# A change to a kernel

A Trainium2 kernel in raw Bass. Each change is traced through the code before it is run; then its result is given, and at the end why.

## The inputs

From the reference program:

~~~python
kernel_name = 'mk_decoder_preln_d1_seqx_r8_2b5367'
~~~

The reference program's inputs, by name, type and shape:

~~~text
x: float32 [16, 64, 512]
ctx_4096: float32 [16, 64, 512]
mask_1x1xSxS2_ff0: float32 [1, 1, 64, 64]
L0_xattn_Wq: float32 [4096, 512]
L0_xattn_Wk: float32 [1024, 512]
L0_xattn_Wv: float32 [1024, 512]
L0_xattn_Wo: float32 [512, 4096]
L0_xattn_q_norm_w: float32 [128]
L0_xattn_k_norm_w: float32 [128]
L0_ffn_gate_w: float32 [16, 512]
L0_ffn_bias: float32 [16]
L0_ffn_Wg: float32 [16, 256, 512]
L0_ffn_Wu: float32 [16, 256, 512]
L0_ffn_Wd: float32 [16, 512, 256]
L0_ffn_Sg: float32 [256, 512]
L0_ffn_Su: float32 [256, 512]
L0_ffn_Sd: float32 [512, 256]
~~~

## The kernel

This version passes the check below. Parts that the changes do not touch are left out, as marked.

~~~python
from contextlib import ExitStack
import concourse.bass as bass
from concourse import mybir
F32 = mybir.dt.float32
F16 = mybir.dt.float16
I32 = mybir.dt.int32
ALU = mybir.AluOpType
ACT = mybir.ActivationFunctionType
AX = mybir.AxisListType
P = 128
B, S, D = 16, 64, 512
T = B * S
NT = T // P
KC = D // P
H, G, HD = 32, 8, 128
HG = H // G
E, I = 16, 256
TOPK = 4
SHARED = E
IC = I // P
SW = 112
TS = 2 * SW
TILES = (T * TOPK + E * (TS - 1)) // TS
NS = 2 * TILES
NTK = NT * TOPK
NJT = -(-T // TS)
# ... lines 27 to 29 left out
WS = 64.0
# ... lines 31 to 34 left out
BANK = 512
def ev(i, per, j):
    return i * per + (j + 1)
def decoder_kernel(nc, x_half, ctx_t, mask, wq, wkv, wo, qk_norm, gate_t, bias, wgu, wd, h_rows, out):
    with ExitStack() as ctx:
        def sb(name, shape, dt=F32):
            return ctx.enter_context(nc.sbuf_tensor(name, shape, dt))
        def sem(name):
            return ctx.enter_context(nc.semaphore(name))
        ps = ctx.enter_context(nc.psum_tensor("ps", [P, 8, BANK], F32))
# ... lines 45 to 47 left out
        ones = sb("ones", [P, P], F16)
# ... lines 49 to 51 left out
        norm_sb = sb("norm_sb", [P, 2])
        wqk = sb("wqk", [P, 1])
        gate_st = sb("gate_st", [P, KC, E])
# ... lines 55 to 61 stand in the diff
        mean = sb("mean", [P, B])
        lnvar = sb("lnvar", [P, B])
        rstd = sb("rstd", [P, B])
# ... lines 65 to 67 left out
        x_res = sb("x_res", [P, NT, D])
# ... lines 69 to 75 left out
        reg_b = sb("reg_b", [P, 4096])
        reg_c = sb("reg_c", [P, 4096])
        xh = reg_x[:, :].rearrange("p (n l) -> p n l", n=B)
# ... lines 79 to 98 left out
        wq_hi = sb("wq_hi", [P, KC, BANK], F16)
        wq_lo = sb("wq_lo", [P, KC, BANK], F16)
# ... lines 101 to 103 left out
        wo_st = sb("wo_st", [P, HG, D])
        wo_hi = sb("wo_hi", [P, HG, D], F16)
        wo_lo = sb("wo_lo", [P, HG, D], F16)
# ... lines 107 to 111 left out
        rk = sb("rk", [P, 2, BANK])
# ... lines 113 to 119 left out
        rowinv = sb("rowinv", [P, 4, 8])
        def flat(buf):
# ... lines 122 to 128 stand in the diff
        z_lo = reg_a[:, 1024:2048].bitcast(F16).rearrange("p (c t) -> p c t", c=IC)
# ... lines 130 to 135 stand in the diff
            return [region[:, col + i * words:col + (i + 1) * words].bitcast(dt) if dt != F32 else
                    region[:, col + i * words:col + (i + 1) * words] for i in range(2)]
        tz_hi = [w.rearrange("p (c s) -> p c s", c=IC) for w in pair(reg_b, 0, IC * TS, F16)]
        tz_lo = [w.rearrange("p (c s) -> p c s", c=IC) for w in pair(reg_b, IC * TS, IC * TS, F16)]
        tsilu, tz32 = (w.rearrange("p (c s) -> p c s", c=IC) for w in pair(reg_b, 2 * IC * TS, IC * TS))
# ... lines 141 to 144 left out
        score = sb("score", [P, NT, E])
        left = sb("left", [P, NT, E])
        top8 = sb("top8", [P, NT, 8])
        sel = sb("sel", [P, NT, E], F16)
        wsum = sb("wsum", [P, NT])
        cw = sb("cw", [P, NT, E])
        below = sb("below", [P, P], F16)
        row_no = sb("row_no", [P, 1])
        count_up = sb("count_up", [P, P])
        count16 = sb("count16", [P, P], F16)
        tile_steps = sb("tile_steps", [P, NJT])
        hi_steps = sb("hi_steps", [P, HI8])
        lo_steps = sb("lo_steps", [P, HI8 - 1])
# ... lines 158 to 164 stand in the diff
        eid = sb("eid", [P, TILES])
        eid_int = sb("eid_int", [P, TILES], I32)
        def carve(buf, *widths):
            ends = [sum(widths[:i]) for i in range(len(widths) + 1)]
            return [flat(buf)[:, i:j] for i, j in zip(ends, ends[1:])]
        tile_cmp, steps_cmp, key, key8 = carve(sq32, TILES * E, NTK * HI8, NT * E, NT * 8)
        tile_cmp = tile_cmp.rearrange("p (n e) -> p n e", e=E)
# ... lines 172 to 179 stand in the diff
        to_row = sb("to_row", [P, NS], I32)
        from_now = sb("from_now", [P, 2, 2], I32)
# ... lines 182 to 184 left out
        x_in = [sem(f"x_in{j}") for j in range(4)]
        ctx_in, mask_in, small_in = sem("ctx_in"), sem("mask_in"), sem("small_in")
        wq_in, wkv_in, wo_in = sem("wq_in"), sem("wkv_in"), sem("wo_in")
        wgu_in = [sem(f"wgu_in{i}") for i in range(2)]
        wd_in = [sem(f"wd_in{i}") for i in range(2)]
        zeroed, consts, dve_consts = sem("zeroed"), sem("consts"), sem("dve_consts")
        chain = sem("chain")
        ctx_hi_done, ctx_split = sem("ctx_hi_done"), sem("ctx_split")
# ... lines 193 to 198 left out
        msg, x1_done, x1_moved = sem("msg"), sem("x1_done"), sem("x1_moved")
        h_done, hT_ps, hT_hi_done, hT_split = sem("h_done"), sem("hT_ps"), sem("hT_hi_done"), sem("hT_split")
        wq_hi_done, wq_split = sem("wq_hi_done"), sem("wq_split")
        wkv_hi_done, wkv_split = sem("wkv_hi_done"), sem("wkv_split")
        wo_hi_done, wo_split = sem("wo_hi_done"), sem("wo_split")
        s_ps, q_ps, k_ps, v_ps = sem("s_ps"), sem("q_ps"), sem("k_ps"), sem("v_ps")
# ... lines 205 to 208 left out
        scaled, masked, max_done, shifted, exp_done = (
            sem("scaled"), sem("masked"), sem("max_done"), sem("shifted"), sem("exp_done"))
# ... lines 211 to 213 left out
        k32_done, ksq32_done, ksq_hi_done, ksq_split = (
            sem("k32_done"), sem("ksq32_done"), sem("ksq_hi_done"), sem("ksq_split"))
        v_hi_done, v_split, k_norm, k_hi_done, k_split = (
            sem("v_hi_done"), sem("v_split"), sem("k_norm"), sem("k_hi_done"), sem("k_split"))
        ln_q, rq_done, ln_k, rk_done, o_added = (
            sem("ln_q"), sem("rq_done"), sem("ln_k"), sem("rk_done"), sem("o_added"))
        gate_hi_done, gate_split, logits, sig_exp, cw_done = (
            sem("gate_hi_done"), sem("gate_split"), sem("logits"), sem("sig_exp"), sem("cw_done"))
        wgu_hi_done, wgu_split, wd_hi_done, wd_split = (
            sem("wgu_hi_done"), sem("wgu_split"), sem("wd_hi_done"), sem("wd_split"))
        gu_ps, silu_done, z32_done, z_hi_done, z_split = (
            sem("gu_ps"), sem("silu_done"), sem("z32_done"), sem("z_hi_done"), sem("z_split"))
        d_ps, d_added, stored = sem("d_ps"), sem("d_added"), sem("stored")
# ... lines 227 to 233 stand in the diff
            sem("tgu_ps"), sem("tsilu_done"), sem("tz32_done"), sem("tz_hi_done"), sem("tz_split"))
        cw_cmp_done = sem("cw_cmp_done")
        td_ps, y_done = sem("td_ps"), sem("y_done")
# ... lines 237 to 461 left out
        def _(act):
# ... lines 463 to 480 left out
            def wkv_chunk(c):
                act.activation(wkv_hi[:, 2 * c:2 * c + 2, :], wkv_st[:, 2 * c:2 * c + 2, :], ACT.Copy,
                               scale=WS).then_inc(wkv_hi_done, 1)
# ... lines 484 to 486 left out
            def first_qT(t):
                act.wait_ge(qT1_ps, t + 1)
                act.activation(qT1[:, 4 * t:4 * t + 4, :], ps[:, 4 + t % 4, :].rearrange("p (j c) -> p j c", c=P),
                               ACT.Copy).then_inc(qT1_done, 1)
            def first_diag(b):
                act.wait_ge(p1_done, b + 1)
                act.wait_ge(diag_zero, 4)
                for k in range(4):
                    rows = slice(32 * k, 32 * k + 32)
                    act.activation(p1_diag[b][rows, :, rows], p1T[rows, b, :].rearrange("p (j m) -> p j m", m=32),
                                   ACT.Copy).then_inc(diag_done, 1)
            for t in range(8):
                first_qT(t)
            first_exp(0)
# ... lines 501 to 515 stand in the diff
                               ACT.Copy).then_inc(hT_hi_done, 1)
            def q_parts(p, u):
# ... lines 518 to 520 left out
                act.activation(q_hi[:, j // 2, 8 * th:8 * th + 8, j % 2, :],
                               bank.rearrange("p (b s) -> p b s", s=S), ACT.Copy).then_inc(q_hi_done, 1)
                if u >= 2:
                    act.wait_ge(sq_split, ev(p, 8, u - 2))
                act.activation(sq32[:, u % 2, :], bank, ACT.Square, scale=4.0 / WS).then_inc(sq32_done, 1)
# ... lines 526 to 532 left out
            def probs_hi(i, t):
                act.wait_ge(pT_ps, ev(i, NT, t))
                act.activation(pT_hi[:, t, :], ps[:, 6 + t % 2, 0:256], ACT.Copy).then_inc(pT_hi_done, 1)
            def heads_hi(i, t):
                act.wait_ge(pv_ps, ev(i, NT, t))
                act.activation(o_hi[:, :, t, :, :].rearrange("p h b s -> p b h s"),
                               ps[:, 0:2, 0:256].rearrange("p b (h s) -> p b h s", s=S),
                               ACT.Copy).then_inc(o_hi_done, 1)
# ... lines 541 to 546 left out
            def k_scale(p, th):
                act.wait_ge(ssq_k_ps, ev(p, 2, th))
                act.activation(rk[:, th, :], ps[:, 4 + th, :], ACT.Ln, scale=1.0 / (16 * HD),
                               bias=eps_ln[:, :]).then_inc(ln_k, 1)
                act.wait_ge(ln_k, ev(p, 2, th))
                act.activation(rk[:, th, :], rk[:, th, :], ACT.Exp, scale=-0.5).then_inc(rk_done, 1)
# ... lines 553 to 555 left out
            def q_rms(p):
                act.wait_ge(ssq_q_ps, p + 1)
                act.activation(rq[:, :], ps[:, 3, 0:32], ACT.Ln, scale=WS * WS / 16, bias=eps_q[:, :]).then_inc(ln_q, 1)
                act.wait_ge(ln_q, p + 1)
                act.activation(rq[:, :], rq[:, :], ACT.Exp, scale=-0.5).then_inc(rq_done, 1)
            def v_hi_part(p, th, bank):
                act.wait_ge(v_ps, ev(p, 2, th))
                act.activation(v_hi[:, 4 * th:4 * th + 4, :], ps[:, bank, :].rearrange("p (t d) -> p t d", d=HD),
                               ACT.Copy).then_inc(v_hi_done, 1)
            def expert_weights_hi(r, par, c):
                if c == 0:
                    act.wait_ge(wgu_in[par], loaded(r, par))
                act.activation(wgu_hi[par][:, c, :], wgu_st[par][:, c, :], ACT.Copy, scale=WS).then_inc(wgu_hi_done, 1)
            def down_weights_hi(r, par, c):
# ... lines 570 to 575 stand in the diff
                    if proj:
# ... lines 577 to 605 stand in the diff
                    if split and t < KC:
# ... lines 607 to 612 stand in the diff
                        expert_weights_hi(0, 0, t)
                    if not proj and KC <= t < KC + IC:
# ... lines 615 to 620 stand in the diff
                        third_norm(t - 1)
                    if not proj and t >= 3:
                        transposed_hi(NT, t - 3, 4 + (t - 3) % 2)
                if split:
                    act.wait_ge(wkv_in, 16 * (i + 3))
# ... lines 626 to 653 left out
            act.activation(score[:, :, :], ps[:, 7, 0:NT * E].rearrange("p (t e) -> p t e", e=E), ACT.Exp,
                           scale=-1.0 / WS).then_inc(sig_exp, 1)
            def z_hi_part(u):
                act.wait_ge(z32_done, u + 1)
                c, th = u % 2, u // 2
                act.activation(z_hi[:, c, th * BANK:(th + 1) * BANK], z32[:, u % 2, :], ACT.Copy).then_inc(z_hi_done, 1)
            for u in range(4):
                act.wait_ge(gu_ps, u + 1)
                if u >= 2:
                    act.wait_ge(z32_done, u - 1)
# ... lines 664 to 669 stand in the diff
                    act.wait_ge(tT_ps, 2 * (r - 1) + j + 1)
                    act.activation(tT_hi[par][:, 2 * j:2 * j + 2, :],
                                   ps[:, 4 + j, 0:2 * TS].rearrange("p (k s) -> p k s", k=2),
                                   ACT.Copy).then_inc(tT_hi_done, 1)
            def gated(r, c):
                act.wait_ge(tgu_ps, 2 * (r - 1) + c + 1)
                act.activation(tsilu[:, c, :], ps[:, c, 0:TS], ACT.Silu, scale=1.0 / WS).then_inc(tsilu_done, 1)
            def gated_hi(r, par, c):
                act.wait_ge(tz32_done, 2 * (r - 1) + c + 1)
                act.activation(tz_hi[par][:, c, :], tz32[:, c, :], ACT.Copy).then_inc(tz_hi_done, 1)
            def weighted(r, par, n, h):
# ... lines 681 to 685 left out
                act.activation(y[par][0:SW, h, :], ps[0:SW, 6 + h, :], ACT.Copy,
                               scale=cw_slot[0:SW, par, h:h + 1]).then_inc(y_done, 1)
# ... lines 688 to 717 left out
        def _(dve):
            steps = [0]
            def then(ins):
                steps[0] += 1
# ... lines 722 to 731 stand in the diff
                dve.wait_ge(swapped, count)
                other = ps[:, bank, 0:2 * B].rearrange("p (n s) -> p n s", s=2)
                dve.tensor_tensor(msum[:, :, :], mv[:, :, :], other, ALU.add)
                then(dve.tensor_tensor(mtmp[:, :], mv[:, :, 0], other[:, :, 0], ALU.subtract))
                then(dve.tensor_tensor(mtmp[:, :], mtmp[:, :], mtmp[:, :], ALU.mult))
                then(dve.scalar_tensor_tensor(lnvar[:, :], mtmp[:, :], 0.5, msum[:, :, 1], ALU.mult, ALU.add))
                dve.tensor_scalar(mean[:, :], msum[:, :, 0], 0.5, None, ALU.mult)
                dve.tensor_scalar(lnvar[:, :], lnvar[:, :], 0.5, None, ALU.mult).then_inc(var_ready, 1)
            for j in range(4):
                dve.wait_ge(x_in[j], 16)
# ... lines 742 to 748 stand in the diff
                dve.tensor_scalar(hq[:, :, n], xh[:, n, :], mean[:, n:n + 1], rstd[:, n:n + 1],
                                  ALU.subtract, ALU.mult).then_inc(h1_done, 1)
            def wq_lo_chunk(c):
                dve.scalar_tensor_tensor(wq_lo[:, c, :], wq_st[:, c, :], WS, wq_hi[:, c, :],
                                         ALU.mult, ALU.subtract).then_inc(wq_split, 1)
            def wkv_lo_chunk(c):
                dve.scalar_tensor_tensor(wkv_lo[:, 2 * c:2 * c + 2, :], wkv_st[:, 2 * c:2 * c + 2, :], WS,
                                         wkv_hi[:, 2 * c:2 * c + 2, :], ALU.mult, ALU.subtract).then_inc(wkv_split, 1)
            def first_shift(b):
# ... lines 758 to 762 left out
                dve.tensor_tensor(blocks, blocks, smx[:, b, :].unsqueeze(2).to_broadcast([P, 16, 32]),
                                  ALU.subtract).then_inc(s1_shift, 1)
            def first_probs(b):
# ... lines 766 to 769 left out
                then(dve.tensor_tensor(blocks, blocks, sinv[:, b, :].unsqueeze(2).to_broadcast([P, 16, 32]), ALU.mult))
                dve.transpose(p1T[:, b, :], e1[:, b, :]).then_inc(p1_done, 1)
            dve.wait_ge(numbers, 7)
            dve.tensor_copy(count16[:, :], count_up[:, :])
# ... lines 774 to 808 stand in the diff
                                  hT_hi[:, :, t * P:(t + 1) * P], ALU.subtract).then_inc(hT_split, 1)
            def v_lo_part(p, th, bank):
# ... lines 811 to 816 stand in the diff
                dve.tensor_scalar(h2[:, n, :], xh[:, n, :], mean[:, n:n + 1], rstd[:, n:n + 1],
                                  ALU.subtract, ALU.mult).then_inc(h2_done, 1)
# ... lines 819 to 822 left out
            def q_lo_part(p, u):
# ... lines 824 to 826 left out
                dve.tensor_tensor(q_lo[:, j // 2, 8 * th:8 * th + 8, j % 2, :],
                                  ps[:, 4 + u % 2, :].rearrange("p (b s) -> p b s", s=S),
                                  q_hi[:, j // 2, 8 * th:8 * th + 8, j % 2, :], ALU.subtract).then_inc(q_split, 1)
# ... lines 830 to 864 left out
            def key_norm(p, th):
# ... lines 866 to 869 left out
                dve.scalar_tensor_tensor(k32[:, th, :], k32[:, th, :], wqk[:, 0:1], rk[:, th, :],
                                         ALU.mult, ALU.mult).then_inc(k_norm, 1)
            def key_lo(p, th):
                cols = slice(th * BANK, (th + 1) * BANK)
                dve.wait_ge(k_hi_done, ev(p, 2, th))
                dve.tensor_tensor(k_lo[:, cols], k32[:, th, :], k_hi[:, cols], ALU.subtract).then_inc(k_split, 1)
            def expert_weights_lo(r, par, c):
                dve.wait_ge(wgu_hi_done, KC * r + c + 1)
                dve.scalar_tensor_tensor(wgu_lo[par][:, c, :], wgu_st[par][:, c, :], WS, wgu_hi[par][:, c, :],
                                         ALU.mult, ALU.subtract).then_inc(wgu_split, 1)
            def down_weights_lo(r, par, c):
                dve.wait_ge(wd_hi_done, IC * r + c + 1)
                dve.scalar_tensor_tensor(wd_lo[par][:, c, :], wd_st[par][:, c, :], WS, wd_hi[par][:, c, :],
# ... lines 883 to 898 stand in the diff
                if att and proj:
                    for b in range(4):
                        scale_scores(i, b)
                for k in range(8 if proj else 0):
                    if att and k < 2:
                        row_max(i, 2 * k)
                        row_max(i, 2 * k + 1)
                    q_lo_part(p, k)
# ... lines 907 to 928 stand in the diff
                elif att:
# ... lines 930 to 932 left out
                for t in range(NT if att or split else 0):
# ... lines 934 to 941 left out
                    if att and proj and t in (1, 2):
                        key_norm(p, t - 1)
# ... lines 944 to 949 stand in the diff
                        expert_weights_lo(0, 0, t - 1)
                    if not proj and 1 + KC <= t < 1 + KC + IC:
                        down_weights_lo(0, 0, t - 1 - KC)
                    if att and t + 1 < NT:
# ... lines 954 to 982 left out
            def shared_z(u):
# ... lines 984 to 986 left out
                dve.scalar_tensor_tensor(z32[:, u % 2, :], ps[:, 2 * (u % 3) + 1, :], 1.0 / WS, silu[:, u % 2, :],
                                         ALU.mult, ALU.mult).then_inc(z32_done, 1)
# ... lines 989 to 996 left out
            then(dve.tensor_reduce(wsum[:, :], top8[:, :, 0:TOPK], AX.X, ALU.add))
            then(dve.memset(top8[:, :, TOPK:8], -NEG))
            for t in range(NT):
                last = dve.match_replace(left[:, t, :], top8[:, t, :], score[:, t, :], NEG)
# ... lines 1001 to 1034 stand in the diff
            then(last)
            then(dve.tensor_scalar(slot[:, :].rearrange("p (t k) -> p t k", k=TOPK), key8[:, :, 0:TOPK], -1.0, None,
                                   ALU.add))
# ... lines 1038 to 1041 left out
            then(dve.scalar_tensor_tensor(slot_rest[:, :], slot_hi[:, :], -float(HI8 * SW), slot[:, :],
                                          ALU.mult, ALU.add))
            then(dve.tensor_tensor(lo_cmp, slot_rest[:, :].unsqueeze(2).to_broadcast([P, NTK, HI8 - 1]),
                                   lo_steps[:, :].unsqueeze(1).to_broadcast([P, NTK, HI8 - 1]), ALU.is_ge))
            then(dve.tensor_reduce(slot_lo[:, :], lo_cmp, AX.X, ALU.add))
# ... lines 1047 to 1064 stand in the diff
            then(dve.scalar_tensor_tensor(row_f[0:SW, :], ps[0:SW, 7, 0:NS], float(T), dump[0:SW, :],
# ... lines 1066 to 1075 stand in the diff
                for j in range(2):
                    dve.wait_ge(tT_hi_done, 2 * (r - 1) + j + 1)
                    dve.tensor_tensor(tT_lo[par][:, 2 * j:2 * j + 2, :],
                                      ps[:, 4 + j, 0:2 * TS].rearrange("p (k s) -> p k s", k=2),
                                      tT_hi[par][:, 2 * j:2 * j + 2, :], ALU.subtract).then_inc(tT_split, 1)
            def gated_up(r, n, c):
# ... lines 1082 to 1084 left out
                dve.scalar_tensor_tensor(tz32[:, c, :], ps[:, c, 256:256 + TS], 1.0 / WS, tsilu[:, c, :],
                                         ALU.mult, ALU.mult).then_inc(tz32_done, 1)
# ... lines 1087 to 1117 left out
        def _(pe):
            def product(dst, terms, chunks):
                n = len(terms) * len(chunks)
                m = 0
                for c in chunks:
                    for lhsT, rhs in terms:
                        last = pe.matmul(dst, lhsT(c), rhs(c), start=(m == 0), stop=(m == n - 1))
                        m += 1
                return last
            def parts(lhs_hi, lhs_lo, rhs_hi, rhs_lo):
# ... lines 1128 to 1173 left out
            def transpose_tokens(t, bank):
                pe.wait_ge(h_done, t + 1)
                if t >= 2:
                    pe.wait_ge(hT_split, NT + t - 1)
                for c in range(KC):
                    last = pe.transpose(ps[:, bank, c * P:(c + 1) * P], h_tok[:, t, c * P:(c + 1) * P], ident[:, :])
                last.then_inc(hT_ps, 1)
# ... lines 1181 to 1224 left out
            def sum_q_squares(p):
                pe.wait_ge(sq_split, 8 * p + 8)
                for t in range(NT):
                    for m in range(2):
                        for r in range(2):
                            col = (t * 2 + m) * 2 + r
                            for n, part in enumerate((sq_hi, sq_lo)):
                                last = pe.matmul(ps[:, 3, col:col + 1],
                                                 part[:, m, 2 * t + r, :, :].rearrange("p h s -> p (h s)"),
                                                 ones[:, 0:1], start=(n == 0), stop=(n == 1))
                last.then_inc(ssq_q_ps, 1)
            def sum_k_squares(p, th):
                pe.wait_ge(ksq_split, ev(p, 2, th))
                pe.matmul(ps[:, 4 + th, :], ones[:, :], ksq_hi[:, th, :], start=True, stop=False)
                pe.matmul(ps[:, 4 + th, :], ones[:, :], ksq_lo[:, th, :], start=False, stop=True).then_inc(ssq_k_ps, 1)
# ... lines 1240 to 1249 left out
            def heads_out(i, t):
                pe.wait_ge(pT_split, ev(i, NT, t))
                if t == 0:
                    pe.wait_ge(scaled, 4 * i + 4)
                else:
                    pe.wait_ge(o_split, ev(i, NT, t - 1))
                for n, (v, pt) in enumerate(((v_hi, pT_hi), (v_hi, pT_lo), (v_lo, pT_hi))):
                    for r in range(2):
                        rows = slice(r * S, (r + 1) * S)
# ... lines 1259 to 1265 stand in the diff
                if t >= 2:
                    pe.wait_ge(o_added, ev(i, NT, t - 2))
# ... lines 1268 to 1274 stand in the diff
                if att:
                    for b in range(4):
# ... lines 1277 to 1281 left out
                if proj:
# ... lines 1283 to 1289 left out
                        project_q(p, u)
                    if att:
# ... lines 1292 to 1308 stand in the diff
                        if t + 1 < NT:
                            heads_out(i, t + 1)
                        if proj and t >= 6:
                            pe.wait_ge(ln_k, ev(p, 2, t - 6))
                            project_v(p, t - 6, t - 2)
                        if not proj and t >= 3:
# ... lines 1315 to 1321 stand in the diff
                project_k(0, th)
            pe.wait_ge(stats1, 2)
            pe.matmul(ps[:, 0, 0:2 * B], swap[:, :], mv[:, :, :].rearrange("p n s -> p (n s)"),
# ... lines 1325 to 1335 left out
            iteration(0, True, True, first=True)
            with pe.Fori(1, G - 1) as i:
# ... lines 1338 to 1344 stand in the diff
                    pe.wait_ge(hT_split, NT + 4)
                if u == 2:
                    pe.wait_ge(hT_split, 2 * NT)
                if u == 1:
                    pe.wait_ge(o_added, NT * G)
# ... lines 1350 to 1353 left out
                for gu in range(2):
                    w = slice(gu * I + c * P, gu * I + (c + 1) * P)
                    last = product(ps[:, 2 * (u % 3) + gu, :],
                                   parts(lambda k: wgu_hi[0][:, k, w], lambda k: wgu_lo[0][:, k, w],
# ... lines 1358 to 1363 stand in the diff
            for t in range(NT):
                rows = slice(t * P, (t + 1) * P)
                last = product(ps[:, 7, t * E:(t + 1) * E],
                               parts(lambda c: hT_hi[:, c, rows], lambda c: hT_lo[:, c, rows],
                                     lambda c: gate_hi[:, c, :], lambda c: gate_lo[:, c, :]), range(KC))
            last.then_inc(logits, 1)
            def shared_down(t):
                if t % 4 == 0:
                    pe.wait_ge(z_split, 2 + t // 2)
# ... lines 1373 to 1399 stand in the diff
                    pe.wait_ge(tT_split, 2 * (r - 1))
                for j in range(2):
# ... lines 1402 to 1431 left out
            def step(r, par, n):
                if n < TILES:
                    transpose_slots(r + 1, 1 - par, n + 1)
                if n == 1:
                    pe.wait_ge(d_added, NT)
# ... lines 1437 to 1442 stand in the diff
def kernel(x, ctx_4096, mask_1x1xSxS2_ff0, L0_xattn_Wq, L0_xattn_Wk, L0_xattn_Wv, L0_xattn_Wo,
           L0_xattn_q_norm_w, L0_xattn_k_norm_w, L0_ffn_gate_w, L0_ffn_bias, L0_ffn_Wg, L0_ffn_Wu,
# ... lines 1445 to 1478 left out
~~~

## The check

Each version is built for the chip and then run in the instruction-level simulator with its race detector on. The run must end, and the outputs must be finite and agree with the reference within bounds. A version can fail by a data race, a semaphore race, a deadlock, NaN or inf, wrong values, a read of memory that it has not written, or a refusal by the build. The simulator fills memory that was never written with NaN and refuses most reads of bytes that still belong to an earlier tile. The race detector takes semaphore waits and drains, with what follows from them, as order. Queue order serves between TensorE's matmuls and transposes, except in the row-tile case below; on another engine it does not order a compute instruction's write after an earlier compute instruction's read, whatever the distance. It also counts as data races, when nothing orders them, two engines on one PSUM bank and 32-partition quadrant, reads included; two matmuls from different row tiles of one tiling mode into one bank and quadrant; and two Pool instructions in which different Q7 cores both read or both write the same 16 partitions, the cores being counted from each operand's start partition. A wait on an engine's compute instruction covers its earlier compute instructions. Most reads of SBUF or PSUM bytes last written under another tensor's name are refused, padding included.

## Change 1, to the kernel above

~~~diff
--- before.py
+++ after.py
@@ -55,7 +55,7 @@
         gate_hi = sb("gate_hi", [P, KC, E], F16)
         gate_lo = sb("gate_lo", [P, KC, E], F16)
         bias_sb = sb("bias_sb", [P, E])
-        bnst = sb("bnst", [P, B, 6])
+        bnst = sb("bnst", [P, B, 2, 6])
         mv = sb("mv", [P, B, 2])
         msum = sb("msum", [P, B, 2])
         mtmp = sb("mtmp", [P, B])
@@ -122,7 +122,7 @@
             return buf[:, :, :].rearrange("p k n -> p (k n)")
         wgu_st = [reg[:, 0:2048].rearrange("p (k n) -> p k n", k=KC) for reg in (reg_c, reg_x)]
         wd_st = [reg[:, 2048:3072].rearrange("p (k n) -> p k n", k=IC) for reg in (reg_c, reg_x)]
-        wgu_hi, wgu_lo = (wq_hi, wo_hi), (wq_lo, wo_lo)
+        wgu_hi, wgu_lo = (wo_hi, wq_hi), (wo_lo, wq_lo)
         wd_hi = [w.rearrange("p (k n) -> p k n", k=IC) for w in (flat(wkv_hi), reg_x[:, 3072:3584].bitcast(F16))]
         wd_lo = [w.rearrange("p (k n) -> p k n", k=IC) for w in (flat(wkv_lo), reg_x[:, 3584:4096].bitcast(F16))]
         z_hi = reg_a[:, 0:1024].bitcast(F16).rearrange("p (c t) -> p c t", c=IC)
@@ -130,6 +130,7 @@
         silu = reg_a[:, 2048:3072].rearrange("p (u n) -> p u n", u=2)
         z32 = reg_a[:, 3072:4096].rearrange("p (u n) -> p u n", u=2)
         on_b = reg_b[:, 0:NTK * SW // 2].bitcast(F16).rearrange("p (c s) -> p c s", s=SW)
+        on_a = reg_b[:, 2048:2048 + NTK * NS // 2].bitcast(F16).rearrange("p (c s) -> p c s", s=NS)
         on_tok = flat(wq_st)[:, 0:NTK * NS // 2].bitcast(F16).rearrange("p (c s) -> p c s", s=NS)
         def pair(region, col, n, dt=F32):
             words = n if dt == F32 else n // 2
@@ -158,7 +159,6 @@
         tok_no = sb("tok_no", [P, NT])
         dump_no = sb("dump_no", [P, NS])
         before = sb("before", [P, E, E])
-        offs = sb("offs", [P, NT + 1, E])
         tiles = sb("tiles", [P, E])
         first_tile = sb("first_tile", [P, E])
         past_tile = sb("past_tile", [P, E])
@@ -172,8 +172,10 @@
         steps_cmp = steps_cmp.rearrange("p (c j) -> p c j", j=HI8)
         key = key.rearrange("p (t e) -> p t e", e=E)
         key8 = key8.rearrange("p (t k) -> p t k", k=8)
-        need, is_eid, slot, slot_hi, slot_lo, slot_rest, slot_a, slot_b, dump, row_f = carve(
-            rk, E * NJT, TILES * E, NTK, NTK, NTK, NTK, NTK, NTK, NS, NS)
+        need, is_eid, slot, slot_hi, slot_lo, slot_rest, dump, row_f = carve(
+            rk, E * NJT, TILES * E, NTK, NTK, NTK, NTK, NS, NS)
+        slot_a = sb("slot_a", [P, NTK], F16)
+        slot_b = sb("slot_b", [P, NTK], F16)
         need = need.rearrange("p (e j) -> p e j", j=NJT)
         is_eid = is_eid.rearrange("p (n e) -> p n e", e=E)
         from_row = sb("from_row", [P, NS], I32)
@@ -227,7 +229,7 @@
         numbers, tables, h_stored, cw_stored = sem("numbers"), sem("tables"), sem("h_stored"), sem("cw_stored")
         sel_done, rank_ps, eid_done, onehots, slot_ps, rows_done = (
             sem("sel_done"), sem("rank_ps"), sem("eid_done"), sem("onehots"), sem("slot_ps"), sem("rows_done"))
-        now, scattered = sem("now"), sem("scattered")
+        now, scattered, tokens_set = sem("now"), sem("scattered"), sem("tokens_set")
         gathered = [sem(f"gathered{i}") for i in range(2)]
         tT_ps, tT_hi_done, tT_split, cw_slot_done = sem("tT_ps"), sem("tT_hi_done"), sem("tT_split"), sem("cw_slot_done")
         tgu_ps, tsilu_done, tz32_done, tz_hi_done, tz_split = (
@@ -501,15 +503,15 @@
             for b in range(1, 4):
                 first_exp(b)
                 first_diag(b - 1)
+            first_diag(3)
+            act.wait_ge(wkv_in, 16)
+            for c in range(2):
+                wkv_chunk(c)
             act.wait_ge(wq_in, 16)
             for c in range(KC):
                 wq_chunk(c)
-            act.wait_ge(wkv_in, 16)
-            for c in range(2):
-                wkv_chunk(c)
             act.wait_ge(small_in, 48)
             act.activation(gate_hi[:, :, :], gate_st[:, :, :], ACT.Copy, scale=WS).then_inc(gate_hi_done, 1)
-            first_diag(3)
             def transposed_hi(base, t, bank):
                 act.wait_ge(hT_ps, base + t + 1)
                 act.activation(hT_hi[:, :, t * P:(t + 1) * P], ps[:, bank, :].rearrange("p (k c) -> p k c", c=P),
@@ -570,6 +572,10 @@
                 if c == 0:
                     act.wait_ge(wd_in[par], loaded(r, par))
                 act.activation(wd_hi[par][:, c, :], wd_st[par][:, c, :], ACT.Copy, scale=WS).then_inc(wd_hi_done, 1)
+            def out_weights_hi(i, c, hi):
+                if c == 0:
+                    act.wait_ge(wo_in, 16 * i + 16)
+                act.activation(hi[:, c, :], wo_st[:, c, :], ACT.Copy, scale=WS).then_inc(wo_hi_done, 1)
             def iteration(i, att, proj, split):
                 p = i + 1
                 for k in range(8):
@@ -577,29 +583,23 @@
                         q_parts(p, k)
                     if att and 1 <= k < 5:
                         soft_exp(i, k - 1)
-                    if att and (4 <= k if proj else k < 4):
-                        if k % 4 == 0:
-                            act.wait_ge(wo_in, 16 * i + 16)
-                            if not proj:
-                                act.wait_ge(s_ps, ev(i, 4, 3))
-                        act.activation(wo_hi[:, k % 4, :], wo_st[:, k % 4, :], ACT.Copy,
-                                       scale=WS).then_inc(wo_hi_done, 1)
+                    if att and proj and k >= 4:
+                        out_weights_hi(i, k - 4, wo_hi)
                     if att and not proj and k == 2:
                         probs_hi(i, 0)
                         probs_hi(i, 1)
-                    if att and not proj and k == 4:
+                    if att and not proj and k == 3:
                         heads_hi(i, 0)
                 if att and proj:
                     k_parts(p, 0)
+                    probs_hi(i, 0)
+                    probs_hi(i, 1)
                     k_parts(p, 1)
+                    heads_hi(i, 0)
                 if proj:
                     q_rms(p)
                 if att and proj:
-                    probs_hi(i, 0)
-                    probs_hi(i, 1)
-                    heads_hi(i, 0)
                     k_scale(p, 0)
-                    k_scale(p, 1)
                 for t in range(NT if att or split else 0):
                     if att and t + 2 < NT:
                         probs_hi(i, t + 2)
@@ -607,6 +607,8 @@
                         if t == 0:
                             act.wait_ge(wq_in, 16 * (i + 3))
                         wq_chunk(t)
+                    if att and proj and not split and t < HG:
+                        out_weights_hi(G - 1, t, wq_hi)
                     if att and proj and t in (3, 4):
                         k_hi_part(p, t - 3)
                     if not proj and t < KC:
@@ -615,6 +617,8 @@
                         down_weights_hi(0, 0, t - KC)
                     if att and t + 1 < NT:
                         heads_hi(i, t + 1)
+                    if att and proj and t == 0:
+                        k_scale(p, 1)
                     if att and proj and t >= 6:
                         v_hi_part(p, t - 6, t - 2)
                     if not proj and t >= 1:
@@ -664,6 +668,10 @@
                 act.activation(silu[:, u % 2, :], ps[:, 2 * (u % 3), :], ACT.Silu, scale=1.0 / WS).then_inc(silu_done, 1)
                 if u >= 1:
                     z_hi_part(u - 1)
+            act.wait_ge(onehots, 1)
+            for t in range(NT):
+                ks = slice(t * TOPK, (t + 1) * TOPK)
+                act.activation(on_tok[:, ks, :], on_a[:, ks, :], ACT.Copy, scale=tok_no[:, t:t + 1]).then_inc(tokens_set, 1)
             z_hi_part(3)
             def slots_hi(r, par):
                 for j in range(2):
@@ -722,10 +730,10 @@
                 ins.then_inc(chain, 1)
                 dve.wait_ge(chain, steps[0])
             def half_rows(n):
-                return dve.bn_stats(bnst[:, n, :], xh[:, n, :])
-            def joined():
+                return dve.bn_stats(bnst[:, n, 0, :], xh[:, n, :])
+            def joined(parts):
                 for n in range(B):
-                    last = dve.bn_aggr(mv[:, n, :], bnst[:, n, :])
+                    last = dve.bn_aggr(mv[:, n, :], bnst[:, n, 0:parts, :])
                 last.then_inc(stats1, 1)
             def row_scales(count, bank):
                 dve.wait_ge(stats1, count)
@@ -742,7 +750,7 @@
                 for n in range(4 * j, 4 * j + 4):
                     last = half_rows(n)
                 then(last)
-            joined()
+            joined(1)
             row_scales(1, 7)
             dve.wait_ge(rstd_ready, 1)
             for n in range(B):
@@ -774,35 +782,30 @@
             dve.tensor_scalar(below[:, :], count_up[:, :], row_no[:, 0:1], None, ALU.is_gt)
             dve.tensor_tensor(before[:, :, :], count_up[:, 0:E].unsqueeze(1).to_broadcast([P, E, E]),
                               count_up[:, 0:E].unsqueeze(2).to_broadcast([P, E, E]), ALU.is_lt)
-            then(dve.memset(offs[:, 0, :], 0.0))
             first_shift(0)
             for b in range(1, 4):
                 first_shift(b)
                 first_probs(b - 1)
             first_probs(3)
-            for c in range(KC):
-                dve.wait_ge(wq_hi_done, c + 1)
-                wq_lo_chunk(c)
-            for c in range(2):
-                dve.wait_ge(wkv_hi_done, c + 1)
-                wkv_lo_chunk(c)
-            dve.wait_ge(gate_hi_done, 1)
-            dve.scalar_tensor_tensor(gate_lo[:, :, :], gate_st[:, :, :], WS, gate_hi[:, :, :],
-                                     ALU.mult, ALU.subtract).then_inc(gate_split, 1)
-            dve.wait_ge(small_in, 48)
-            dve.tensor_tensor(wqk[:, :], norm_sb[:, 0:1], norm_sb[:, 1:2], ALU.mult).then_inc(dve_consts, 1)
             dve.wait_ge(x_plus_h, 4)
             xl = xh.rearrange("p n l -> p l n")
             for u in range(8):
                 dve.wait_ge(msg, u + 1)
                 part = xl[:, 32 * u:32 * u + 32, :]
-                last = dve.tensor_tensor(part, part, ps[:, (u + 4) % 8, :].rearrange("p (l n) -> p l n", n=B),
-                                         ALU.add).then_inc(x1_done, 1)
+                dve.tensor_tensor(part, part, ps[:, (u + 4) % 8, :].rearrange("p (l n) -> p l n", n=B),
+                                  ALU.add).then_inc(x1_done, 1)
+                if u == 3:
+                    for c in range(2):
+                        dve.wait_ge(wkv_hi_done, c + 1)
+                        wkv_lo_chunk(c)
+                    dve.wait_ge(x1_done, 4)
+                    for n in range(B):
+                        last = dve.bn_stats(bnst[:, n, 0, :], xh[:, n, 0:P])
             dve.wait_ge(x1_done, 8)
             for n in range(B):
-                last = half_rows(n)
+                last = dve.bn_stats(bnst[:, n, 1, :], xh[:, n, P:2 * P])
             then(last)
-            joined()
+            joined(2)
             def transposed_lo(base, t, bank):
                 dve.wait_ge(hT_hi_done, base + t + 1)
                 dve.tensor_tensor(hT_lo[:, :, t * P:(t + 1) * P], ps[:, bank, :].rearrange("p (k c) -> p k c", c=P),
@@ -811,6 +814,14 @@
                 dve.wait_ge(v_hi_done, ev(p, 2, th))
                 dve.tensor_tensor(v_lo[:, 4 * th:4 * th + 4, :], ps[:, bank, :].rearrange("p (t d) -> p t d", d=HD),
                                   v_hi[:, 4 * th:4 * th + 4, :], ALU.subtract).then_inc(v_split, 1)
+            for c in range(KC):
+                dve.wait_ge(wq_hi_done, c + 1)
+                wq_lo_chunk(c)
+            dve.wait_ge(gate_hi_done, 1)
+            dve.scalar_tensor_tensor(gate_lo[:, :, :], gate_st[:, :, :], WS, gate_hi[:, :, :],
+                                     ALU.mult, ALU.subtract).then_inc(gate_split, 1)
+            dve.wait_ge(small_in, 48)
+            dve.tensor_tensor(wqk[:, :], norm_sb[:, 0:1], norm_sb[:, 1:2], ALU.mult).then_inc(dve_consts, 1)
             row_scales(2, 0)
             dve.wait_ge(rstd_ready, 2)
             for n in range(B):
@@ -883,16 +894,16 @@
                                          ALU.mult, ALU.subtract).then_inc(wd_split, 1)
             def third_stats(t):
                 dve.wait_ge(o_added, ev(G - 1, NT, t))
-                then(dve.bn_stats(bnst[:, t, :], x_res[:, t, :]))
-                then(dve.bn_aggr(mv[:, t, :], bnst[:, t, :]))
+                then(dve.bn_stats(bnst[:, t, 0, :], x_res[:, t, :]))
+                then(dve.bn_aggr(mv[:, t, :], bnst[:, t, 0:1, :]))
                 dve.tensor_copy(lnvar[:, t:t + 1], mv[:, t, 1:2]).then_inc(var_ready, 1)
             def third_norm(t):
                 dve.wait_ge(rstd_ready, 3 + t)
                 dve.tensor_scalar(h_tok[:, t, :], x_res[:, t, :], mv[:, t, 0:1], rstd[:, t:t + 1],
                                   ALU.subtract, ALU.mult).then_inc(h_done, 1)
-            def wo_lo_chunk(i, c):
+            def out_weights_lo(i, c, hi, lo):
                 dve.wait_ge(wo_hi_done, ev(i, HG, c))
-                dve.scalar_tensor_tensor(wo_lo[:, c, :], wo_st[:, c, :], WS, wo_hi[:, c, :],
+                dve.scalar_tensor_tensor(lo[:, c, :], wo_st[:, c, :], WS, hi[:, c, :],
                                          ALU.mult, ALU.subtract).then_inc(wo_split, 1)
             def iteration(i, att, proj, split):
                 p = i + 1
@@ -907,22 +918,19 @@
                     if att and 2 <= k < 6:
                         normalise(i, k - 2)
                     if att and k >= 4:
-                        wo_lo_chunk(i, k - 4)
+                        out_weights_lo(i, k - 4, wo_hi, wo_lo)
                 if not proj:
                     scale_scores(i, 0)
                     scale_scores(i, 1)
                     row_max(i, 0)
                     scale_scores(i, 2)
                     row_max(i, 1)
-                    wo_lo_chunk(i, 0)
                     normalise(i, 0)
                     scale_scores(i, 3)
                     row_max(i, 2)
                     probs_lo(i, 0)
                     probs_lo(i, 1)
                     normalise(i, 1)
-                    for c in range(1, HG):
-                        wo_lo_chunk(i, c)
                     row_max(i, 3)
                     heads_lo(i, 0)
                     normalise(i, 2)
@@ -944,6 +952,8 @@
                     if split and 2 <= t < 2 + KC:
                         dve.wait_ge(wq_hi_done, ev(i + 2, KC, t - 2))
                         wq_lo_chunk(t - 2)
+                    if att and proj and not split and 2 <= t < 2 + HG:
+                        out_weights_lo(G - 1, t - 2, wq_hi, wq_lo)
                     if att and proj and t in (5, 6):
                         key_lo(p, t - 5)
                     if not proj and 1 <= t < 1 + KC:
@@ -1001,34 +1011,20 @@
             then(last)
             dve.tensor_tensor(sel[:, :, :], left[:, :, :], score[:, :, :], ALU.not_equal).then_inc(sel_done, 1)
             dve.tensor_scalar(wsum[:, :], wsum[:, :], 1e-20, WS, ALU.add, ALU.mult).then_inc(sel_done, 1)
-            dve.wait_ge(sel_done, 2)
-            dve.tensor_tensor(cw[:, :, :], sel[:, :, :], score[:, :, :], ALU.mult)
-            then(dve.reciprocal(wsum[:, :], wsum[:, :]))
-            dve.tensor_tensor(cw[:, :, :], cw[:, :, :], wsum[:, :].unsqueeze(2).to_broadcast([P, NT, E]),
-                              ALU.mult).then_inc(cw_done, 1)
             shared_z(0)
             dve.wait_ge(rank_ps, 1)
             rank = ps[:, 6, 0:NT * E].rearrange("p (t e) -> p t e", e=E)
-            total = ps[:, 6, NT * E:2 * NT * E].rearrange("p (t e) -> p t e", e=E)
-            for t in range(NT):
-                then(dve.tensor_tensor(offs[:, t + 1, :], offs[:, t, :], total[:, t, :], ALU.add))
-            then(dve.tensor_tensor(need[:, :, :], offs[:, NT, :].unsqueeze(2).to_broadcast([P, E, NJT]),
+            total = ps[:, 6, NT * E:(NT + 1) * E]
+            then(dve.tensor_tensor(need[:, :, :], total.unsqueeze(2).to_broadcast([P, E, NJT]),
                                    tile_steps[:, :].unsqueeze(1).to_broadcast([P, E, NJT]), ALU.is_gt))
             then(dve.tensor_reduce(tiles[:, :], need[:, :, :], AX.X, ALU.add))
             then(dve.tensor_tensor(before[:, :, :], before[:, :, :],
                                    tiles[:, :].unsqueeze(1).to_broadcast([P, E, E]), ALU.mult))
             then(dve.tensor_reduce(first_tile[:, :], before[:, :, :], AX.X, ALU.add))
             then(dve.tensor_tensor(past_tile[:, :], first_tile[:, :], tiles[:, :], ALU.add))
-            then(dve.tensor_tensor(tile_cmp[:, :, :], past_tile[:, :].unsqueeze(1).to_broadcast([P, TILES, E]),
-                                   count_up[:, 0:TILES].unsqueeze(2).to_broadcast([P, TILES, E]), ALU.is_le))
-            then(dve.tensor_reduce(eid[:, :], tile_cmp[:, :, :], AX.X, ALU.add))
-            then(dve.tensor_scalar(eid[:, :], eid[:, :], float(E - 1), None, ALU.min))
-            dve.tensor_copy(eid_int[:, :], eid[:, :]).then_inc(eid_done, 1)
             shared_z(1)
             then(dve.tensor_scalar(first_tile[:, :], first_tile[:, :], float(TS), 1.0, ALU.mult, ALU.add))
-            then(dve.tensor_tensor(key[:, :, :], offs[:, 0:NT, :],
-                                   first_tile[:, :].unsqueeze(1).to_broadcast([P, NT, E]), ALU.add))
-            then(dve.tensor_tensor(key[:, :, :], key[:, :, :], rank, ALU.add))
+            then(dve.tensor_tensor(key[:, :, :], rank, first_tile[:, :].unsqueeze(1).to_broadcast([P, NT, E]), ALU.add))
             then(dve.tensor_tensor(key[:, :, :], key[:, :, :], sel[:, :, :], ALU.mult))
             for t in range(NT):
                 last = dve.max(key8[:, t, :], key[:, t, :])
@@ -1047,18 +1043,26 @@
             dve.scalar_tensor_tensor(slot_a[:, :], slot_hi[:, :], float(HI8), slot_lo[:, :], ALU.mult, ALU.add)
             then(dve.scalar_tensor_tensor(slot_b[:, :], slot_lo[:, :], -float(SW), slot_rest[:, :], ALU.mult, ALU.add))
             shared_z(2)
+            dve.tensor_tensor(on_a, slot_a[:, :].unsqueeze(2).to_broadcast([P, NTK, NS]),
+                              count16[:, 0:NS].unsqueeze(1).to_broadcast([P, NTK, NS]), ALU.is_equal).then_inc(onehots, 1)
             shared_z(3)
-            for c in range(NTK):
-                dve.tensor_scalar(on_tok[:, c, :], count16[:, 0:NS], slot_a[:, c:c + 1], tok_no[:, c // TOPK:c // TOPK + 1],
-                                  ALU.is_equal, ALU.mult)
-                last = dve.tensor_scalar(on_b[:, c, :], count16[:, 0:SW], slot_b[:, c:c + 1], None, ALU.is_equal)
-            last.then_inc(onehots, 1)
+            dve.tensor_tensor(on_b, slot_b[:, :].unsqueeze(2).to_broadcast([P, NTK, SW]),
+                              count16[:, 0:SW].unsqueeze(1).to_broadcast([P, NTK, SW]), ALU.is_equal).then_inc(onehots, 1)
+            dve.wait_ge(sel_done, 2)
+            dve.tensor_tensor(cw[:, :, :], sel[:, :, :], score[:, :, :], ALU.mult)
+            then(dve.reciprocal(wsum[:, :], wsum[:, :]))
+            dve.tensor_tensor(cw[:, :, :], cw[:, :, :], wsum[:, :].unsqueeze(2).to_broadcast([P, NT, E]),
+                              ALU.mult).then_inc(cw_done, 1)
+            then(dve.tensor_tensor(tile_cmp[:, :, :], past_tile[:, :].unsqueeze(1).to_broadcast([P, TILES, E]),
+                                   count_up[:, 0:TILES].unsqueeze(2).to_broadcast([P, TILES, E]), ALU.is_le))
+            then(dve.tensor_reduce(eid[:, :], tile_cmp[:, :, :], AX.X, ALU.add))
+            then(dve.tensor_scalar(eid[:, :], eid[:, :], float(E - 1), None, ALU.min))
+            dve.tensor_copy(eid_int[:, :], eid[:, :]).then_inc(eid_done, 1)
             def shared_add(t):
                 dve.wait_ge(d_ps, t + 1)
-                dve.scalar_tensor_tensor(x_res[:, t, :], ps[:, t % 4, :], 1.0 / WS, x_res[:, t, :],
+                dve.scalar_tensor_tensor(x_res[:, t, :], ps[:, t % 7, :], 1.0 / WS, x_res[:, t, :],
                                          ALU.mult, ALU.add).then_inc(d_added, 1)
-            for t in range(4):
-                shared_add(t)
+            shared_add(0)
             dve.wait_ge(slot_ps, 1)
             then(dve.scalar_tensor_tensor(dump[0:SW, :], ps[0:SW, 7, 0:NS], 0.0, dump_no[0:SW, :],
                                           ALU.is_equal, ALU.mult))
@@ -1066,10 +1070,10 @@
                                           ALU.add, ALU.add))
             dve.tensor_copy(to_row[0:SW, :], row_f[0:SW, :])
             dve.tensor_scalar(from_row[0:SW, :], row_f[0:SW, :], float(T - 1), None, ALU.min).then_inc(rows_done, 1)
+            for t in range(1, NT):
+                shared_add(t)
             for c in range(KC):
                 expert_weights_lo(1, 1, c)
-            for t in range(4, NT):
-                shared_add(t)
             then(dve.tensor_tensor(is_eid[:, :, :], eid[:, :].unsqueeze(2).to_broadcast([P, TILES, E]),
                                    count_up[:, 0:E].unsqueeze(1).to_broadcast([P, TILES, E]), ALU.is_equal))
             def slots_lo(r, par):
@@ -1259,7 +1263,7 @@
                         last = pe.matmul(ps[:, r, 0:256], v[rows, t, :], pt[rows, t, :],
                                          start=(n == 0), stop=(n == 2))
                 last.then_inc(pv_ps, 1)
-            def output(i, t):
+            def output(i, t, hi, lo):
                 pe.wait_ge(o_split, ev(i, NT, t))
                 if t == 0:
                     pe.wait_ge(wo_split, HG * i + HG)
@@ -1268,7 +1272,7 @@
                 product(ps[:, 2 + t % 2, :],
                         parts(lambda h: o_hi[:, h, t, :, :].rearrange("p b s -> p (b s)"),
                               lambda h: o_lo[:, h, t, :, :].rearrange("p b s -> p (b s)"),
-                              lambda h: wo_hi[:, h, :], lambda h: wo_lo[:, h, :]),
+                              lambda h: hi[:, h, :], lambda h: lo[:, h, :]),
                         range(HG)).then_inc(o_ps, 1)
             def iteration(i, att, proj, first=False):
                 p = i + 1
@@ -1292,17 +1296,17 @@
                         for th in range(2):
                             pe.wait_ge(q_split, ev(p, 8, 6 + th))
                             project_k(p, th)
-                        pe.wait_ge(scaled, 4 * i + 4)
                     else:
                         pe.wait_ge(v_split, 2)
-                    sum_q_squares(p)
+                        sum_q_squares(p)
                 if att:
                     transpose_probs(i, 0)
                     transpose_probs(i, 1)
                     if proj:
                         sum_k_squares(p, 0)
-                        sum_k_squares(p, 1)
                     heads_out(i, 0)
+                    if proj:
+                        sum_q_squares(p)
                     for t in range(NT):
                         if t + 2 < NT:
                             transpose_probs(i, t + 2)
@@ -1315,7 +1319,9 @@
                             transpose_tokens(t - 3, 4 + (t - 3) % 2)
                         if proj and t == 1:
                             pe.wait_ge(ln_q, p + 1)
-                        output(i, t)
+                        output(i, t, *((wo_hi, wo_lo) if proj else (wq_hi, wq_lo)))
+                        if proj and t == 0:
+                            sum_k_squares(p, 1)
             pe.wait_ge(ctx_split, KC)
             for th in range(2):
                 pe.wait_ge(x1_done, th + 1)
@@ -1338,7 +1344,6 @@
                 iteration(i, True, True)
             iteration(G - 1, True, False)
             transpose_tokens(NT - 3, 4 + (NT - 3) % 2)
-            transpose_tokens(NT - 2, 4 + (NT - 2) % 2)
             def shared_unit(u):
                 if u == 0:
                     pe.wait_ge(wgu_split, KC)
@@ -1358,6 +1363,7 @@
                                          lambda k: hT_hi[:, k, cols], lambda k: hT_lo[:, k, cols]), range(KC))
                 last.then_inc(gu_ps, 1)
             shared_unit(0)
+            transpose_tokens(NT - 2, 4 + (NT - 2) % 2)
             transpose_tokens(NT - 1, 4 + (NT - 1) % 2)
             pe.wait_ge(gate_split, 1)
             pe.wait_ge(hT_split, 2 * NT)
@@ -1373,27 +1379,31 @@
                 if t == 0:
                     pe.wait_ge(wd_split, IC)
                     pe.wait_ge(z32_done, 4)
-                if t >= 4:
-                    pe.wait_ge(d_added, t - 3)
+                if t == 6:
+                    pe.wait_ge(onehots, 1)
+                if t == 7:
+                    pe.wait_ge(d_added, 1)
                 rows = slice(t * P, (t + 1) * P)
-                product(ps[:, t % 4, :],
+                product(ps[:, t % 7, :],
                         parts(lambda c: z_hi[:, c, rows], lambda c: z_lo[:, c, rows],
                               lambda c: wd_hi[0][:, c, :], lambda c: wd_lo[0][:, c, :]), range(IC)).then_inc(d_ps, 1)
             shared_unit(1)
             pe.wait_ge(sel_done, 1)
-            chosen = sel[:, :, :].rearrange("p t e -> p (t e)")
-            pe.matmul(ps[:, 6, 0:NT * E], below[:, :], chosen, start=True, stop=True)
-            pe.matmul(ps[:, 6, NT * E:2 * NT * E], ones[:, :], chosen, start=True, stop=True).then_inc(rank_ps, 1)
+            for t in range(NT + 1):
+                for k in range(min(t + 1, NT)):
+                    last = pe.matmul(ps[:, 6, t * E:(t + 1) * E], below[:, :] if k == t else ones[:, :], sel[:, k, :],
+                                     start=(k == 0), stop=(k == min(t, NT - 1)))
+            last.then_inc(rank_ps, 1)
             for u in range(2, 4):
                 shared_unit(u)
-            for t in range(4):
+            for t in range(7):
                 shared_down(t)
-            pe.wait_ge(onehots, 1)
+            pe.wait_ge(onehots, 2)
+            pe.wait_ge(tokens_set, NT)
             for k in range(NTK):
                 last = pe.matmul(ps[0:SW, 7, 0:NS], on_b[:, k, :], on_tok[:, k, :], start=(k == 0), stop=(k == NTK - 1))
             last.then_inc(slot_ps, 1)
-            for t in range(4, NT):
-                shared_down(t)
+            shared_down(7)
             def transpose_slots(r, par, n):
                 pe.wait_ge(gathered[par], slots_read(r, par))
                 if n >= 2:
@@ -1437,6 +1447,7 @@
                 gate_up(r, par, n)
                 if n >= 2:
                     down(r - 1, 1 - par, n - 1)
+            pe.wait_ge(d_added, 6)
             transpose_slots(1, 1, 1)
             rounds(pe, step)
             down(TILES, TILES % 2, TILES)
~~~

### Trace

1. Hunks in order:
- `bnst` becomes `[P,B,2,6]`; `wgu_hi/lo` swap which pair is parity 0; `on_a` is added at `reg_b[:,2048:]`; `offs` goes; `slot_a/slot_b` become F16 tensors; `tokens_set` is added.
- ACT: wkv chunks precede wq chunks, and `first_diag(3)` moves up. Wo for head 7 is converted in iteration 6 into `wq_hi`. Probs, heads and k scaling are reordered, and `on_tok` is made on ACT.
- DVE: x1 statistics are split in halves, wkv/wq lo chunks move, `out_weights_lo` takes buffers, and ranks come whole from PSUM. One-hots become two instructions, cw and eid move later, `shared_add` uses bank `t % 7`.
- PE: `sum_q_squares` and `sum_k_squares(p,1)` move later, `output` takes hi/lo, one token transpose follows `shared_unit(0)`. Ranks accumulate over tiles, seven `shared_down` precede the slot product, and `d_added` 6 is awaited.

2. Sizes. TILES = 7664//224 = 34, NS = 68, NTK = 32, NJT = 5. `on_b` takes words 0 to 1791 of `reg_b`, and `on_a` takes 2048 to 3135; they are disjoint. `rk` carve: 80+544+128+136 = 888 of 1024. SBUF growth: 384+128-576 bytes, a decrease.

3. x1 statistics. `xh` is `[P,16,256]`. After u = 3, columns 0 to 127 are added, and `wait_ge(x1_done, 4)` precedes `bn_stats(... xh[:, n, 0:P])`. Trips u = 4 to 7 write columns 128 to 255, followed by `wait_ge(x1_done, 8)` and the second half. Does `bn_aggr` see part 0? `then(last)` waits on a later DVE instruction, which covers the earlier ones. Equal counts aggregate to the row's moments. The overwrite of `bnst[:,n,0]` follows `wait_ge(stats1, 1)` in `row_scales`. Closed.

4. Can DVE stall at u = 3 on `wkv_hi_done`? ACT reaches wkv after `first_diag(3)`, which needs `p1_done` 4, and `first_probs(3)` is earlier on DVE. The wq lo chunks need only `wq_hi_done`, which ACT makes next without DVE. No cycle among the printed lines. The DMA queues that reload these stages are left out.

5. Wo for head 7. In the branch `att and proj and not split`, ACT writes `wq_hi[:,t]` at t = 0 to 3. Is PE still reading `wq_hi` for queries? `q_parts(p,7)` came earlier on ACT and consumes the last query product, and PE matmuls complete in order, so all wq reads are over. DVE's write of `wq_lo` follows `wo_hi_done` 29 to 32, hence the same point. Counts: iteration 6 ends at 28, the new chunks give 32, and `output(7,0)` waits `wo_split` 32. `wo_in` is awaited at 128; its DMA can need only `wo_split` 28, given at k = 7 of iteration 6. The queue's own lines are left out, as are the ACT and DVE calls that set `split`.

6. Shared weights now go to `wo_hi`, written in iteration 7 at t < 4. Does `output(6,7)` still read it? `heads_hi(7,0)` waited `pv_ps` 57, incremented by a PE matmul behind output(6,7). This replaces the removed `s_ps` wait. DVE's earlier read of `wo_hi` is ordered through `wo_split` 28, which PE awaited. Parity 1 now overwrites `wq_hi`, last read by output(7,·), exactly the lifetime `wo_hi` had before; its ACT call is left out.

7. Last iteration: `heads_hi(7,0)` stands at k = 3, before `soft_exp(3)`. PE `heads_out(7,0)` needs `pT_split` and `scaled` 32. DVE issues `scale_scores(i,3)` and `row_max(i,2)` before `probs_lo`, and none of these needs `soft_exp(3)`. No cycle.

8. Key and query sums. The removed `scaled` wait guarded bank 3; now `sum_q_squares` follows `heads_out(i,0)`, whose t == 0 branch waits `scaled` 4i+4. Output(1), the next bank-3 writer, waits `ln_q`. `sum_k_squares(p,1)` writes bank 5 after output(i,0) and waits `ksq_split`; ACT `k_scale(p,1)` sits at its t = 0 after `heads_hi(1)`. PE's t = 0 needs only `probs_lo` 0 and 1 and `heads_lo(0)` from DVE. DVE's `key_norm(p,1)` comes at t = 2. `project_v(p,1,5)` at t = 7 waits `ln_k` for th = 1. Closed.

9. Token transposes: `shared_unit(0)` uses banks 0 and 1 and waits `hT_split` NT+4, which needs tokens 0 to 3. Transposes 6 and 7 go to banks 4 and 5 and do not wait on its readers. `shared_unit(2)`, on banks 4 and 5, waits `hT_split` 2NT.

10. Ranks: group t = 0 has one matmul with `below`, start and stop; t = 4 has four `ones` and one `below`; t = 8 has eight `ones`, stopping at k = 7. Groups in bank 6 run one after another, so the clearing of written bits harms no open sum (the Trainium skill, PSUM page: a start clears the bits, not the data). Columns 0 to 143 fit. `rank` now includes earlier tiles, and `total` is `[P,16]`, equal to the old last `offs`. The key arithmetic agrees: rank + first_tile·224 + 1. Each new DVE instruction has one PSUM tensor input.

11. `sel` is read by the key multiply without the old `sel_done` 2 wait. Chain waits on later DVE instructions cover it. `cw` still waits `sel_done` 2; `past_tile` survives the change of `first_tile`; `tile_cmp` and the other `sq32` pieces are disjoint.

12. One-hots. `slot_a` is at most 67 and `slot_b` at most 111, exact in F16. The `then` on `slot_b` covers `slot_a`. ACT multiplies `on_a` by `tok_no`, at most 1024 in magnitude, exact in F16; ACT's read of `tok_no` follows `onehots` 1, after DVE's `wait_ge(numbers, 7)`. That `tok_no` lies within those seven is unprinted, but the old DVE read relied on no printed later wait. PE waits `onehots` 2 and `tokens_set` 8, both complete counts.

13. Deadlock around `z_hi_part(3)`? ACT waits `onehots` 1, made after `shared_z(2)`, which needs ACT only to the `silu` write of loop trip u = 2. Then DVE `shared_z(3)` gives z32 4 and ACT gives z_hi 4. PE now needs `z_split` 4 at t = 4, before `slot_ps`. Could z_lo(3) stand behind DVE's `slot_ps` wait? From `shared_z(3)` to the old `shared_add(4)`, which needed it, every old DVE line is printed and none writes `z_lo`; so z_lo(3) does not stand behind the `slot_ps` wait in DVE's own stream. Closed on DVE; the `z_lo` write itself is left out.

14. Banks of `shared_down`: t = 0 to 5 are free after `z32_done` 4; t = 6 waits `onehots` 1, after DVE's last rank read; t = 7 reuses bank 0 after `d_added` 1, and DVE's `shared_add(0)` precedes its `slot_ps` wait. `transpose_slots(1,1,1)` uses banks 4 and 5 after `d_added` 6, meaning tiles 0 to 5. `gate_up(1)` still waits `d_added` 8, and `down` on banks 6 and 7 comes later.

15. `reg_b` words 2048 to 3135: earlier and later users are partly left out (141 to 144). The printed expert views end at word 1791, and `on_a` is last read before `tokens_set` 8, hence before `slot_ps` and `rows_done`.

16. No fault is found in printed lines. The riskiest new access is the write of head 7's Wo into `wq_hi` in iteration 6, closed by `q_parts(p,7)` ahead of it on ACT and `wait_ge(wo_in, 16 * i + 16)`. What remains is unprinted queue code, the `z_lo` write and the other users of `reg_b`. The forecast is a pass.

Verdict before the run: it passes the check (chance of passing: 79 in 100).

### Result

The version passed the check.

## Why change 1 passed

A near version failed with a data race:

~~~text
PsumBankConflict: PSUM bank conflict (core 0): PE WRITE(ps) and the earlier DVE READ(ps) both use PSUM bank 4, partitions 0-31, and nothing orders them: the earlier instruction is DVE instruction #832 and engine PE is only synchronized with DVE instructions through #828.
[cut]
~~~

From that version to this one:

~~~diff
--- before.py
+++ after.py
@@ -1448,4 +1448,5 @@
                 if n >= 2:
                     down(r - 1, 1 - par, n - 1)
+            pe.wait_ge(d_added, 6)
             transpose_slots(1, 1, 1)
             rounds(pe, step)
~~~

The easiest place to break is the first expert transpose. `shared_down` and `shared_add` now use bank `t % 7` instead of `t % 4`, so DVE reads bank 4 for tile 4 and bank 5 for tile 5. `transpose_slots(1, 1, 1)` makes PE write the banks that are then read as `ps[:, 4 + j, 0:2 * TS]`, again 4 and 5.

`pe.wait_ge(d_added, 6)` stands directly before that call. DVE adds tiles 0 to 5 in order, one increment each, so six cover the last shared reads of both banks.

The near version lacks only this line. Its message names a PE write and DVE read #832 on bank 4, with PE synchronized only through #828. Likely #828 is the `from_row` instruction that raises `rows_done`, and #832 is `shared_add(4)`: tiles 1 to 4 follow it. Waiting for the gathered rows therefore did not cover the adds. With the old `t % 4`, the shared adds stayed on banks 0 to 3.

The deciding rule is in the message and in the Trainium skill's PSUM page: two engines on one bank and quadrant must be ordered, reads included. By that page the unordered pair can raise a collision on the chip; that was not run there.

The trace in hindsight. The forecast was right. Step 14 decided it: `d_added` 6 covers tiles 0 to 5, hence banks 4 and 5. Step 16 nevertheless named the `wq_hi` write as the riskiest access.

Step 8 is false where it says PE's t = 0 "needs only `probs_lo` 0 and 1 and `heads_lo(0)` from DVE": `output(i,0)` also executes `pe.wait_ge(wo_split, HG * i + HG)`. In these iterations DVE issues those chunks at k = 4 to 7, so the order still closes.

Steps 4, 5, 7, 12, 13 and 15 rested partly on left-out DMA queue code, helper bodies, the `z_lo` write, the contents of `numbers` and other `reg_b` users. The pass settles those doubts for the simulator.

To carry over. When a PSUM rotation is widened, as from `t % 4` to `t % 7`, list the next writer of each newly used bank. Check that its wait covers the last read by the other engine, not merely an earlier instruction on that engine.
